# A change to a kernel

A Trainium2 kernel in raw Bass. Each change is traced through the code before it is run; then its result is given, and at the end why.

## The inputs

From the reference program:

~~~python
kernel_name = 'mk_flamingo_gated_d1_seqx_r4_573a83'
~~~

The reference program's inputs, by name, type and shape:

~~~text
x: float32 [16, 128, 256]
ctx_1024: float32 [16, 128, 256]
g_xattn: float32 [1]
g_ffn: float32 [1]
L0_xattn_Wq: float32 [256, 256]
L0_xattn_bq: float32 [256]
L0_xattn_Wk: float32 [256, 256]
L0_xattn_bk: float32 [256]
L0_xattn_Wv: float32 [256, 256]
L0_xattn_bv: float32 [256]
L0_xattn_Wo: float32 [256, 256]
L0_xattn_bo: float32 [256]
L0_ffn_Wg: float32 [256, 16]
L0_ffn_W1: float32 [16, 256, 512]
L0_ffn_b1: float32 [16, 512]
L0_ffn_W11: float32 [16, 256, 512]
L0_ffn_b11: float32 [16, 512]
L0_ffn_W2: float32 [16, 512, 256]
L0_ffn_b2: float32 [16, 256]
L0_ffn_Ws1: float32 [256, 1024]
L0_ffn_bs1: float32 [1024]
L0_ffn_Ws11: float32 [256, 1024]
L0_ffn_bs11: float32 [1024]
L0_ffn_Ws2: float32 [1024, 256]
L0_ffn_bs2: float32 [256]
~~~

## The kernel

This version passes the check below. Parts that the changes do not touch are left out, as marked.

~~~python
from contextlib import ExitStack
import concourse.bass as bass
from concourse import mybir
P = 128
F32 = mybir.dt.float32
F32R = mybir.dt.float32r
I32 = mybir.dt.int32
U32 = mybir.dt.uint32
ALU = mybir.AluOpType
ACT = mybir.ActivationFunctionType
AX = mybir.AxisListType
TILES = 16
D = 256
DC = D // P
# ... lines 15 to 21 left out
E = 16
# ... lines 23 to 29 left out
PAIRS = TILES // 2
UNITS = 4
TOKENS = TILES * P
TOPK = 2
BLOCKS = (TOPK * TOKENS + E * (P - 1)) // P
# ... lines 35 to 38 left out
ITEMS = E + 2
USLOTS = 2
WSLOTS = 3
UCOLS = 2 * DC * HID
DCOLS = HC * D
BCOLS = 2 * HID + D
# ... lines 45 to 55 stand in the diff
C_IT = C_IB + BLOCKS
CONSTS = C_IT + TILES
B_Q, B_K, B_V, B_S1, B_S11 = 0, DC, 2 * DC, 3 * DC, 3 * DC + SC
BIASES = 3 * DC + 2 * SC
def flamingo_layer(nc, x, ctx_t, attn_w, col_bias, bo, g_xattn, g_ffn, w_gate, up_w, down_w, expert_bias,
                   bs2, consts, out):
    es = ExitStack()
    with es:
        def sb(name, shape, dt=F32):
            return es.enter_context(nc.sbuf_tensor(name, shape, dt))
        def sem(name):
            return es.enter_context(nc.semaphore(name))
# ... lines 68 to 70 left out
        mid = es.enter_context(nc.psum_tensor("mid", [P, 2, 512], F32))
# ... lines 72 to 74 left out
        const = sb("const", [P, CONSTS])
        ident = const[:, C_ID:C_ID + P]
# ... lines 77 to 81 left out
        xfT_hi = sb("xfT_hi", [P, DC, TOKENS], F32R)
# ... lines 83 to 86 left out
        dring = sb("dring", [P, WSLOTS, DCOLS])
        bring = sb("bring", [P, WSLOTS, BCOLS])
        xsT_hi = sb("xsT_hi", [P, 2, D], F32R)
        xsT_lo = sb("xsT_lo", [P, 2, D], F32R)
# ... lines 91 to 97 stand in the diff
        oh = sb("oh", [P, PAD + TILES, E])
        run = sb("run", [P, 2, PAD + TILES, E])
        pre = sb("pre", [P, 2, E // 2 + E])
        pos_f = sb("pos_f", [P, TOPK, TILES])
        pos = sb("pos", [P, TOPK, TILES], U32)
        gate = sb("gate", [P, TOPK, TILES])
# ... lines 104 to 106 left out
        blk_end = sb("blk_end", [P, E], I32)
# ... lines 108 to 110 left out
        def part(cols):
# ... lines 112 to 114 left out
        kblk = part(2 * RH * CTX).rearrange("p (s h k) -> p s h k", s=2, h=RH)
        probs = part(2 * HG * CTX).rearrange("p (s h k) -> p s h k", s=2, h=HG)
        pT = part(2 * 4 * P).rearrange("p (g h q) -> p g h q", g=2, h=4)
        wqkvo = part(4 * DC * D).rearrange("p (w c n) -> p w c n", w=4, c=DC)
        vpad = part(2 * UNITS * HG * CW).rearrange("p (s u h c) -> p s u h c", s=2, u=UNITS, h=HG)
        xn = part(2 * D).rearrange("p (b n) -> p b n", b=2)
        xnT = part(DC * 2 * P).rearrange("p (c n) -> p c n", c=DC)
        ctxT = part(DC * 2 * CTX).rearrange("p (c n) -> p c n", c=DC)
        ctxT_1 = part(DC * 2 * CTX).rearrange("p (c n) -> p c n", c=DC)
        qT = part(DC * 2 * P).rearrange("p (c n) -> p c n", c=DC)
        kT = part(DC * 2 * CTX).rearrange("p (c n) -> p c n", c=DC)
        outT = part(UNITS * P).rearrange("p (u q) -> p u q", u=UNITS)
        bo_bc = part(D)
        bo_g = part(D)
        taken[0] = 0
        gshT = part(2 * HC * 512).rearrange("p (s c n) -> p s c n", s=2, c=HC)
        sil = part(2 * 512).rearrange("p (s n) -> p s n", s=2)
        rt = part(4 * TILES * E).rearrange("p (i n) -> p i n", i=4)
        blk_cmp = part(BLOCKS * E).rearrange("p (b e) -> p b e", e=E)
        taken[0] -= (4 * TILES + BLOCKS) * E
        blocks_at = taken[0]
        hb1 = part(2 * HID).rearrange("p (s n) -> p s n", s=2)
        hb11 = part(2 * HID).rearrange("p (s n) -> p s n", s=2)
        gg = part(2 * HID).rearrange("p (s n) -> p s n", s=2)
        gT = part(2 * HID).rearrange("p (s c n) -> p s c n", s=2, c=HC)
        xs = part(XBUFS * D).rearrange("p (s n) -> p s n", s=XBUFS)
        ysb = part(2 * D).rearrange("p (s n) -> p s n", s=2)
        raw = part(2 * UCOLS).rearrange("p (s n) -> p s n", s=2)
# ... lines 143 to 145 left out
        last_bank = (last, work, mid[:, 0, :], mid[:, 1, :])
        raw_first = dring[:, 1:WSLOTS, :].rearrange("p s n -> p (s n)")
        yg_a = xf_all[:, :, :].rearrange("p (t k) n -> p t k n", k=TOPK)
        yg_b = arena[:, blocks_at:blocks_at + GATHERS * TOPK * D].rearrange("p (t k n) -> p t k n", t=GATHERS, k=TOPK)
        xfs = sb("xfs", [P, 2, D])
        xfT = sb("xfT", [P, DC, 2 * P])
# ... lines 152 to 155 left out
        ve1 = sb("ve1", [P, 2])
        ve2 = sb("ve2", [P, 2])
        rs1 = sb("rs1", [P, 2])
        rs2 = sb("rs2", [P, 2])
        mhalf = sb("mhalf", [P, 1])
# ... lines 161 to 171 left out
        xfT_ready = sem("xfT_ready")
# ... lines 173 to 186 left out
        raw_first_loaded = sem("raw_first_loaded")
# ... lines 188 to 197 left out
        xfT_hi_kept = sem("xfT_hi_kept")
# ... lines 199 to 207 left out
        ln1_var = sem("ln1_var")
        ln1_rstd = sem("ln1_rstd")
# ... lines 210 to 228 left out
        heads_copied = sem("heads_copied")
        o_ps = sem("o_ps")
        o_taken = sem("o_taken")
        xf_ready = sem("xf_ready")
# ... lines 233 to 238 stand in the diff
        rank_taken = sem("rank_taken")
        table_ready = sem("table_ready")
        pos_ready = sem("pos_ready")
        gate_exp_in = sem("gate_exp_in")
# ... lines 243 to 284 left out
        LAST = PAIRS - 1
        @block.sync
        def _(sp):
            sp.dma_start(x_all[:, 0:2, :], x[:, 0:2, :]).then_inc(x_head_loaded, 16)
            sp.dma_start(const[:, :], consts).then_inc(const_loaded, 16)
# ... lines 290 to 299 left out
            sp.dma_start(wg_pad[:, :, 0:E], w_gate).then_inc(wg_loaded, 16)
            def load_raw(i):
                sp.dma_start(raw[:, i % 2, :], up_w[i]).then_inc(raw_odd if i % 2 else raw_even, 16)
            def load_down(i):
                done = w_odd if i % 2 else w_even
                sp.dma_start(dring[:, i % WSLOTS, :], down_w[i]).then_inc(done, 16)
                if 0 < i <= E:
# ... lines 307 to 315 left out
            sp.dma_start(raw_first, up_w[0]).then_inc(raw_first_loaded, 16)
# ... lines 317 to 325 left out
            sp.dma_start(raw_first, up_w[1]).then_inc(raw_odd, 16)
# ... lines 327 to 334 left out
            sp.wait_ge(scattered, 16 * TILES * TOPK)
# ... lines 336 to 338 left out
            for i in range(3, ITEMS):
# ... lines 340 to 344 left out
                else:
                    end = sp.value_load(blk_end[0:1, bass.ds(i - WSLOTS - 1, 1)], min_val=1, max_val=BLOCKS)
                    sp.wait_ge(y_ready, end)
# ... lines 348 to 353 left out
        def _(pe):
            mm, tr = nc.tensor.matmul, nc.tensor.transpose
# ... lines 356 to 427 left out
            def router(j):
                pe.wait_ge(xfT_ready, j + 1)
# ... lines 430 to 434 left out
            def pair(j, slot, ahead, ahead2, behind):
                for u in range(UNITS):
                    if behind and u == 0:
                        pe.wait_ge(lg_taken, j - 1) if not isinstance(j, int) or j > 1 else pe.wait_ge(xnT_ready, j + 2)
                        project_out(j - 1, 0)
                    if u < 2:
                        scores(j, u + 2)
                    elif ahead:
                        scores(j + 1, u - 2)
                    if behind and u == 1:
                        pe.wait_ge(kT_ready, DC * j + 2 * DC) if ahead else pe.wait_ge(o_taken, 2 * j - 1)
                        project_out(j - 1, 1)
                    if not behind and u == 0:
                        pe.wait_ge(v_copied, j + 2)
                        project_xnT(j + 1)
                    if ahead and behind and u == 2:
                        pe.wait_ge(qT_ready, DC * j + 2 * DC)
                        project_v(j + 1)
                    if ahead2 and u == 3:
                        pe.wait_ge(xfT_ready, j) if behind else pe.wait_ge(qT_ready, DC * j + 2 * DC)
                        project_xnT(j + 2)
                    transpose_probs(j, u)
                    if ahead and u == 0:
                        pe.wait_ge(o_taken, 2 * j - 1) if behind else pe.wait_ge(xnT_ready, j + 2)
                        project_k(j + 1)
                    if ahead and u == 1:
                        pe.wait_ge(o_taken, 2 * j) if behind else pe.wait_ge(kT_ready, DC * j + 2 * DC)
                        project_q(j + 1)
                    if behind and u == 2:
                        pe.wait_ge(v_copied, j + 2) if ahead else pe.wait_ge(o_taken, 2 * j)
                        transpose_xf(j - 1)
                    if behind and u == 3:
                        if ahead2:
                            pe.wait_ge(xnT_ready, j + 3)
                        router(j - 1)
                    weigh_values(j, u, slot)
            pe.wait_ge(const_loaded, 16)
            project_xnT(0, mid[:, 0, :])
# ... lines 473 to 476 left out
            project_v(0, mid[:, 1, :])
# ... lines 478 to 483 left out
            pair(0, 0, True, True, False)
            pair(1, 1, True, True, True)
            with pe.Fori(1, LAST // 2) as i:
                for q in range(2):
                    pair(2 * i + q, q, True, True, True)
            pair(LAST - 1, 0, True, False, True)
            pair(LAST, 1, False, False, True)
            def shared_up(s, c, halves=range(2)):
# ... lines 492 to 496 left out
                x_hi = [xfT_hi[:, k, GROUP * P * g:GROUP * P * (g + 1)] for k in range(DC)]
                x_lo = [xfT_lo[:, k, GROUP * P * g:GROUP * P * (g + 1)] for k in range(DC)]
                for w in halves:
                    for k in range(DC):
                        o = (w * DC + k) * HID + c * P
                        w_hi, w_lo = u_hi[:, slot, o:o + P], u_lo[:, slot, o:o + P]
                        mm(big[:, c % 2, w, :], w_hi, x_hi[k], start=(k == 0), stop=False)
                        mm(big[:, c % 2, w, :], w_hi, x_lo[k], start=False, stop=False)
                        i = mm(big[:, c % 2, w, :], w_lo, x_hi[k], start=False, stop=(k == DC - 1))
# ... lines 506 to 510 left out
            def shared_down(s, tiles=range(GROUP)):
                slot = (ITEMS - 1) % WSLOTS if s >= TILES // GROUP else 0
                for t in tiles:
# ... lines 514 to 516 left out
                    for c in range(HC):
                        if t == 0:
                            pe.wait_ge(gsh_ready, HC * s + c + 1)
                        i = mm(zbank[t % 2][:, 0:D], gshT[:, s % 2, c, t * P:(t + 1) * P], dring[:, slot, c * D:(c + 1) * D],
                               start=(c == 0), stop=(c == HC - 1))
                    i.then_inc(z_ps, 1)
            pe.wait_ge(lg_taken, LAST)
            project_out(LAST, 0)
            project_out(LAST, 1, last)
# ... lines 526 to 529 left out
            pe.wait_ge(o_taken, 2 * LAST + 2)
            transpose_xf(LAST)
            shared_up(0, 1, [1])
            router(LAST)
# ... lines 534 to 542 stand in the diff
            shared_up(1, 1)
            shared_up(1, 2)
            shared_up(1, 3)
            pe.wait_ge(w_even, 32)
            shared_down(0)
            pe.wait_ge(xfT_kept, PAIRS)
# ... lines 549 to 552 left out
            def item_of(b):
                return pe.value_load(blk_item[0:1, bass.ds(b, 1)], min_val=1, max_val=E)
            def transpose_rows(b, q):
                pe.wait_ge(xs_loaded[q], 4 * (b - q) + 16)
                if not (isinstance(b, int) and b < 1):
# ... lines 558 to 561 left out
            def up(b, p):
# ... lines 563 to 568 left out
                if not (isinstance(b, int) and b < 2):
                    pe.wait_ge(h_taken, b - 1)
                for w in range(2):
                    for k in range(DC):
                        o = (w * DC + k) * HID
                        x_hi, x_lo = xsT_hi[:, p, k * P:(k + 1) * P], xsT_lo[:, p, k * P:(k + 1) * P]
                        mm(big[:, p, w, :], x_hi, u_hi[:, slot, o:o + HID], start=(k == 0), stop=False)
                        mm(big[:, p, w, :], x_hi, u_lo[:, slot, o:o + HID], start=False, stop=False)
                        i = mm(big[:, p, w, :], x_lo, u_hi[:, slot, o:o + HID], start=False, stop=(k == DC - 1))
                i.then_inc(up_ps, 1)
            def transpose_hidden(b, p):
                pe.wait_ge(g_ready, b + 1)
                if not (isinstance(b, int) and b < 1):
                    pe.wait_ge(gT_ready, b)
                for c in range(HC):
                    i = tr(mid[:, 0, c * P:(c + 1) * P], gg[:, p, c * P:(c + 1) * P], ident)
                i.then_inc(gt_ps, 1)
            def down(b, p):
                slot = pe.snap(item_of(b) % WSLOTS)
                pe.wait_ge(gT_ready, b + 1)
                if not (isinstance(b, int) and b < 1):
                    pe.wait_ge(y_ready, b)
                for c in range(HC):
                    i = mm(mid[:, 1, 0:D], gT[:, p, c, :], dring[:, slot, c * D:(c + 1) * D], start=(c == 0), stop=(c == HC - 1))
                i.then_inc(down_ps, 1)
            pe.wait_ge(table_ready, 1)
            pe.wait_ge(rank_taken, 1)
            pe.wait_ge(z_taken, 3 * GROUP)
            def slot(n, q, rows, ahead):
                p = q % 2
                if ahead:
# ... lines 600 to 617 left out
            with pe.Fori(1, LOOPED // 4) as i:
# ... lines 619 to 629 left out
            def last_down(n):
# ... lines 631 to 638 left out
                for t in range(GROUP):
# ... lines 640 to 643 left out
                    mm(last_bank[t][:, 0:D], g_hi, w_hi, start=(c == 0), stop=False)
                    mm(last_bank[t][:, 0:D], g_hi, w_lo, start=False, stop=False)
                    i = mm(last_bank[t][:, 0:D], g_lo, w_hi, start=False, stop=(c == HC - 1))
                    if c == HC - 1:
                        i.then_inc(z_ps, 1)
                    elif t == GROUP - 1:
# ... lines 650 to 656 left out
        def _(act):
# ... lines 658 to 661 left out
            def exps(j, u):
                n = 4 * j + u
                act.wait_ge(negmax_ready, n + 1)
                if not (isinstance(n, int) and n < 2):
# ... lines 666 to 670 left out
            def copy_probs(j, u):
                n = 4 * j + u
                if not (isinstance(n, int) and n < 1):
                    act.wait_ge(av_ready, n)
                for g in range(1 if isinstance(j, int) and j == LAST and u > 0 else 2):
                    act.wait_ge(pt_ready, 2 * n + g + 1)
                    nc.scalar.activation(pT[:, g, :, :].rearrange("p h q -> p (h q)"), mid[:, g, :], ACT.Copy) \
                        .then_inc(pt_copied, 1)
            def copy_heads(j, u):
                n = 4 * j + u
# ... lines 681 to 692 stand in the diff
                        exps(j + 1, u - 2)
                    copy_heads(j, u)
                    if u == 2 and ahead2:
                        load_context(j + 2)
# ... lines 697 to 707 stand in the diff
                nc.scalar.activation(u_hi[:, 1, part], raw_first[:, part], ACT.Copy).then_inc(next_hi, 1)
            def shared_silu(s, c):
                n = HC * s + c
                o = B_S1 + HC * (s // (TILES // GROUP)) + c
# ... lines 712 to 721 left out
            def silu(b, p):
                act.wait_ge(h1_ready, b + 1)
                if isinstance(b, int) and b < 1:
# ... lines 725 to 728 left out
            def copy_hidden(b, p):
                act.wait_ge(gt_ps, b + 1)
                if not (isinstance(b, int) and b < 2):
                    act.wait_ge(down_ps, b - 1)
                nc.scalar.activation(gT[:, p, :, :].rearrange("p c n -> p (c n)"), mid[:, 0, :], ACT.Copy).then_inc(gT_ready, 1)
            def load_rows(b, q):
                act.wait_ge(xs_ps, b - XBUFS + 1)
                act.dma_start(xs[:, q, :], sorted_x[bass.ds(b * P, P), :]).then_inc(xs_loaded[q], 16)
            def store_rows(b, p):
                act.wait_ge(y_ready, b + 1)
                act.dma_start(sorted_y[bass.ds(b * P, P), :], ysb[:, p, :]).then_inc(y_st_odd if p else y_st_even, 16)
            def slot(n, q, rows, store, ahead):
                if rows:
                    load_rows(n + AHEAD, (q + AHEAD) % XBUFS)
                if ahead:
# ... lines 744 to 747 left out
            act.wait_ge(scattered, 16 * TILES * TOPK)
# ... lines 749 to 756 left out
            with act.Fori(1, LOOPED // 4) as i:
# ... lines 758 to 761 left out
            def round_hidden(n):
# ... lines 763 to 766 left out
                nc.scalar.activation(gs_hi[:, n % 2, :], gshT[:, h % 2, c, :], ACT.Copy).then_inc(gs_hi_ready, 1)
# ... lines 768 to 778 left out
        def _(dve):
# ... lines 780 to 782 left out
            def link(ins):
                links[0] += 1
                ins.then_inc(dve_step, 1)
                dve.wait_ge(dve_step, base[0] + links[0])
            def carry():
                v.memset(carrier[:, :], 0.0)
            def norm_var(src, mv, ve, b, done):
# ... lines 790 to 793 left out
                v.tensor_scalar(ve[:, b:b + 1], mv[:, b, 1:2], EPS, None, ALU.add).then_inc(done, 1)
            def ln1_stats(j, b):
                norm_var(x_all[:, 2 * j + b, :], mv1, ve1, b, ln1_var)
            def ln1_apply(j, b):
                dve.wait_ge(ln1_rstd, 2 * j + b + 1)
                if not (isinstance(j, int) and j < 1):
                    dve.wait_ge(xnT_ps, j)
                v.tensor_scalar(xn[:, b, :], x_all[:, 2 * j + b, :], mv1[:, b, 0:1], rs1[:, b:b + 1],
                                ALU.subtract, ALU.mult).then_inc(xn_ready, 1)
            def add_attention(j, b, bank=work):
# ... lines 804 to 806 left out
                v.scalar_tensor_tensor(out=x_all[:, n, :], in0=bank[:, 0:D], scalar=tanh_g[:, 0:1], in1=x_all[:, n, :],
                                       op0=ALU.mult, op1=ALU.add).then_inc(o_taken, 1)
# ... lines 809 to 812 left out
            def ln2_apply(j, b):
                n = 2 * j + b
                dve.wait_ge(ln2_rstd, n + 1)
                if not (isinstance(j, int) and j < 1):
                    dve.wait_ge(xf_kept, 32 * j)
                v.tensor_scalar(xfs[:, b, :], x_all[:, n, :], mv2[:, b, 0:1], rs2[:, b:b + 1],
                                ALU.subtract, ALU.mult).then_inc(xf_ready, 1)
# ... lines 820 to 824 left out
            def row_inv(j, u):
                n = 4 * j + u
                dve.wait_ge(exps_done, n + 1)
                if not (isinstance(n, int) and n < 2):
                    dve.wait_ge(probs_ready, n - 1)
                v.reciprocal(rinv[:, u % 2, :], rsum[:, u % 2, :]).then_inc(rinv_ready, 1)
            def normalise_upper(j, u):
                dve.wait_ge(rinv_ready, 4 * j + u + 1)
                v.tensor_tensor(probs[:, u % 2, 4:HG, :], probs[:, u % 2, 4:HG, :],
                                rinv[:, u % 2, 4:HG].unsqueeze(2).to_broadcast([P, HG - 4, CTX]), ALU.mult).then_inc(upper_ready, 1)
            def copy_upper(j, u):
                n = 4 * j + u
                dve.wait_ge(av_ready, n)
                dve.wait_ge(pt_ready, 2 * n + 2)
                v.tensor_copy(pT[:, 1, :, :].rearrange("p h q -> p (h q)"), mid[:, 1, :]).then_inc(pt_copied, 1)
            def copy_xnT(j, bank=work):
                dve.wait_ge(xnT_ps, j + 1)
                if not (isinstance(j, int) and j < 1):
                    dve.wait_ge(q_ps, j)
                v.tensor_copy(xnT.rearrange("p c n -> p (c n)"), bank[:, :]).then_inc(xnT_ready, 1)
            def copy_k(j):
                dve.wait_ge(k_ps, j + 1)
                if not (isinstance(j, int) and j < 1):
                    dve.wait_ge(kblk_ready, 4 * j)
                for m in range(DC):
                    v.tensor_scalar(kT[:, m, :], work[:, m * 2 * P:(m + 1) * 2 * P], bias[:, B_K + m:B_K + m + 1], None, ALU.add) \
                        .then_inc(kT_ready, 1)
            def copy_q(j, bank=work):
                dve.wait_ge(q_ps, j + 1)
                if not (isinstance(j, int) and j < 1):
                    dve.wait_ge(scores_ready, 4 * j)
                for m in range(DC):
                    v.tensor_scalar(qT[:, m, :], bank[:, m * 2 * P:(m + 1) * 2 * P], bias[:, B_Q + m:B_Q + m + 1], SCALE,
                                    ALU.add, ALU.mult).then_inc(qT_ready, 1)
            def copy_v(j, slot, bank=work):
                dve.wait_ge(v_ps, j + 1)
                if not (isinstance(j, int) and j < 2):
# ... lines 862 to 864 left out
            def copy_xfT(j):
                dve.wait_ge(xfT_ps, j + 1)
                if not (isinstance(j, int) and j < 1):
                    dve.wait_ge(lg_ps, j)
                    dve.wait_ge(xfT_kept, j)
                v.tensor_copy(xfT[:, :, :].rearrange("p c n -> p (c n)"), work[:, :]).then_inc(xfT_ready, 1)
            def choose_copy(j):
                dve.wait_ge(lg_ps, j + 1)
                v.tensor_copy(logits[:, :, :], work[:, 0:2 * P].rearrange("p (b e) -> p b e", b=2)[:, :, 0:E]) \
# ... lines 874 to 879 stand in the diff
                link(ins)
# ... lines 881 to 905 stand in the diff
                return ins
            def last_slot(u):
                j = LAST
                if u < 2:
                    add_attention(j - 1, u)
                if u == 0:
                    row_max(j, 2)
# ... lines 913 to 924 stand in the diff
                    ln2_apply(j - 1, 1)
                if u == 2:
                    row_inv(j, 3)
                    normalise_upper(j, 3)
                    copy_xfT(j - 1)
# ... lines 930 to 932 left out
            def pair(j, slot, ahead, behind, ahead2):
                for u in range(UNITS):
                    final = isinstance(j, int) and j == LAST
                    if final:
                        last_slot(u)
                        continue
                    if behind and u < 2:
                        add_attention(j - 1, u)
                    if ahead2 and u == 3:
                        copy_xnT(j + 2)
                    if u < 2:
                        row_max(j, u + 2)
                    elif ahead:
                        row_max(j + 1, u - 2)
                    if u < UNITS - 1:
                        row_inv(j, u + 1)
                    elif ahead:
                        row_inv(j + 1, 0)
                    if not behind and u == 0:
                        copy_xnT(j + 1)
                    if behind and u < 2:
                        ln2_stats(j - 1, u)
                    if ahead2 and u == 0:
                        ln1_stats(j + 2, 0)
                    if ahead and u < 2:
                        (copy_k, copy_q)[u](j + 1)
                    if ahead2 and u == 1:
# ... lines 960 to 975 stand in the diff
            v.memset(oh[:, 0:PAD, :], 0.0)
            v.memset(run[:, :, 0:PAD, :], 0.0)
            v.memset(pre[:, :, :], 0.0)
            v.memset(mhalf[:, :], -0.5).then_inc(half_ready, 1)
# ... lines 980 to 986 left out
            copy_xnT(0, mid[:, 0, :])
# ... lines 988 to 994 left out
            copy_v(0, 0, mid[:, 1, :])
# ... lines 996 to 999 left out
            copy_v(1, 1)
            row_inv(0, 0)
            dve.wait_ge(x_loaded, 16)
            dve.wait_ge(tanh_ready, 1)
# ... lines 1004 to 1010 stand in the diff
                    pair(2 * i + q, q, True, True, True)
            assert links[0] - before == LINKS, links[0] - before
            base[0] = (LAST // 2 - 2) * LINKS
            pair(LAST - 1, 0, True, True, False)
            pair(LAST, 1, False, True, False)
            def copy_rows(b, p):
                dve.wait_ge(xs_ps, b + 1)
                if not (isinstance(b, int) and b < 2):
# ... lines 1019 to 1022 left out
            def shared_hidden(s, chunks):
                for c in chunks:
# ... lines 1025 to 1029 left out
                    v.scalar_tensor_tensor(out=gshT[:, s % 2, c, :], in0=big[:, c % 2, 1, :], scalar=bias[:, o:o + 1],
                                           in1=sil[:, c % 2, :], op0=ALU.add, op1=ALU.mult).then_inc(gsh_ready, 1)
            def add_shared(s, tiles=range(GROUP)):
                h, g = divmod(s, TILES // GROUP)
                for t in tiles:
# ... lines 1035 to 1038 left out
                        dve.wait_ge(combined, min(tile + 1, TILES - GROUP - 1) if g == 2 else tile + 1)
                    bank = last_bank[t] if h > 0 else zbank[t % 2]
                    v.scalar_tensor_tensor(out=x_all[:, tile, :], in0=bank[:, 0:D], scalar=tanh_g[:, 1:2],
                                           in1=x_all[:, tile, :], op0=ALU.mult, op1=ALU.add).then_inc(z_taken, 1)
                    dve.wait_ge(z_taken, n + 1)
# ... lines 1044 to 1058 stand in the diff
                return rt[:, i, :].rearrange("p (t e) -> p t e", t=TILES)
            ROUND = float(1 << 23)
            AT = E // 2
            dve.wait_ge(totals_ps, 1)
            link(v.tensor_scalar(cnt[:, 0, :], mid[:, 1, 0:E], P / 2 - 0.5, 1.0 / P, ALU.add, ALU.mult))
            link(v.tensor_scalar(cnt[:, 1, :], cnt[:, 0, :], ROUND, None, ALU.add))
            link(v.tensor_scalar(pre[:, 0, AT:], cnt[:, 1, :], -ROUND, 1.0, ALU.add, ALU.max))
            cur, step = 0, 1
            while step < E:
                link(v.tensor_tensor(pre[:, 1 - cur, AT:], pre[:, cur, AT:], pre[:, cur, AT - step:AT + E - step], ALU.add))
# ... lines 1069 to 1079 stand in the diff
            v.tensor_copy(pos[:, :, :], pos_f[:, :, :]).then_inc(pos_ready, 1)
            shared_hidden(1, [0])
            v.tensor_copy(blk_end[:, :], ends)
            link(v.tensor_tensor(blk_cmp[:, :, :], ends.unsqueeze(1).to_broadcast([P, BLOCKS, E]),
                                 const[:, C_IB:C_IB + BLOCKS].unsqueeze(2).to_broadcast([P, BLOCKS, E]), ALU.is_le))
            link(v.tensor_reduce(blk_f[:, :], blk_cmp[:, :, :], AX.X, ALU.add))
            v.tensor_scalar(blk_item[:, :], blk_f[:, :], float(E - 1), 1.0, ALU.min, ALU.add).then_inc(table_ready, 1)
            def next_lo(n):
                part = slice(n * UCOLS // NEXT_PIECES, (n + 1) * UCOLS // NEXT_PIECES)
                dve.wait_ge(next_hi, n + 1)
                return v.tensor_tensor(u_lo[:, 1, part], raw_first[:, part], u_hi[:, 1, part], ALU.subtract)
            next_lo(0)
            for n in range(1, NEXT_PIECES):
                shared_hidden(1, [n])
                ins = next_lo(n)
            ins.then_inc(split_done, 1)
# ... lines 1096 to 1105 left out
            link(v.tensor_scalar(gtmp[:, 2, :], gtmp[:, 1, :], 1.0, None, ALU.add))
            link(v.reciprocal(gtmp[:, 0, :], gtmp[:, 2, :]))
            link(v.tensor_scalar(gate[:, 0, :], gtmp[:, 0, :], tanh_g[:, 1:2], None, ALU.mult))
            v.tensor_tensor(gate[:, 1, :], gate[:, 0, :], gtmp[:, 1, :], ALU.mult).then_inc(gates_ready, 1)
            def slot_of(b):
                item = dve.value_load(blk_item[0:1, bass.ds(b, 1)], min_val=1, max_val=E)
                return dve.snap(item % WSLOTS)
            def add_biases(b, p):
                slot = slot_of(b)
                dve.wait_ge(up_ps, b + 1)
                if not (isinstance(b, int) and b < 2):
                    dve.wait_ge(s_ready, b - 1)
                    dve.wait_ge(g_ready, b - 1)
                v.tensor_tensor(hb1[:, p, :], big[:, p, 0, :], bring[:, slot, 0:HID], ALU.add).then_inc(h1_ready, 1)
                v.tensor_tensor(hb11[:, p, :], big[:, p, 1, :], bring[:, slot, HID:2 * HID], ALU.add).then_inc(h_taken, 1)
            def hidden(b, p):
                dve.wait_ge(s_ready, b + 1)
                dve.wait_ge(h_taken, b + 1)
                if not (isinstance(b, int) and b < 2):
                    dve.wait_ge(gt_ps, b - 1)
                v.tensor_tensor(gg[:, p, :], last[:, :], hb11[:, p, :], ALU.mult).then_inc(g_ready, 1)
            def add_out_bias(b, p):
                slot = slot_of(b)
                dve.wait_ge(down_ps, b + 1)
                if not (isinstance(b, int) and b < 2):
                    dve.wait_ge(y_st_odd if p else y_st_even, 8 * (b - p))
                v.tensor_tensor(ysb[:, p, :], mid[:, 1, 0:D], bring[:, slot, 2 * HID:BCOLS], ALU.add).then_inc(y_ready, 1)
            dve.wait_ge(table_ready, 1)
            def slot(n, q, rows, ahead):
                p = q % 2
                if ahead:
# ... lines 1137 to 1139 left out
                if ahead:
# ... lines 1141 to 1151 left out
            with dve.Fori(1, LOOPED // 4) as i:
# ... lines 1153 to 1164 left out
            def combine(t):
                n, yg = t % GATHERS, yg_b if t >= GATHERS else yg_a
                dve.wait_ge(gathered[t // GROUP], 32 * GROUP)
                link(v.scalar_tensor_tensor(out=x_all[:, t, :], in0=yg[:, n, 0, :], scalar=gate[:, 0, t:t + 1], in1=x_all[:, t, :],
                                            op0=ALU.mult, op1=ALU.add))
                v.scalar_tensor_tensor(out=x_all[:, t, :], in0=yg[:, n, 1, :], scalar=gate[:, 1, t:t + 1], in1=x_all[:, t, :],
                                       op0=ALU.mult, op1=ALU.add).then_inc(combined, 1)
# ... lines 1172 to 1190 left out
                    combine(TILES - 2)
                if h > 0 and c == 1 and n not in (9, 13):
                    add_shared(3 + h)
            add_shared(7)
# ... lines 1195 to 1205 stand in the diff
                    pool.wait_ge(xf_ready, 2 * j)
                g.tensor_tensor(rs2[:, b:b + 1], ve2[:, b:b + 1], mhalf[:, :], ALU.pow).then_inc(ln2_rstd, 1)
            def spread_keys(j, u):
                b, m = divmod(u, 2)
# ... lines 1210 to 1212 left out
                if not (isinstance(n, int) and n < 2):
                    pool.wait_ge(scores_ready, n - 1)
                g.tensor_tensor(kblk[:, u % 2, :, :],
                                kT[:, m, b * CTX:(b + 1) * CTX].unsqueeze(1).to_broadcast([P, RH, CTX]),
                                head_mask[:, :].unsqueeze(2).to_broadcast([P, RH, CTX]), ALU.mult) \
                    .then_inc(kblk_ready, 1)
            def bias_x(j):
                pool.wait_ge(xn_ready, 2 * j + 2)
                rows = x_all[:, bass.ds(2 * j, 2), :]
                g.tensor_tensor(rows, rows, bo_g.unsqueeze(1).to_broadcast([P, 2, D]), ALU.add).then_inc(x_biased, 1)
            def normalise(j, u):
                n = 4 * j + u
                pool.wait_ge(rinv_ready, n + 1)
                heads = 4 if isinstance(j, int) and j == LAST and u > 0 else HG
# ... lines 1227 to 1238 stand in the diff
                pool.wait_ge(hi_done, before + 1)
# ... lines 1240 to 1249 stand in the diff
                        normalise(j, u + 1)
                    elif ahead:
# ... lines 1252 to 1273 stand in the diff
            spread_keys(0, 0)
            spread_keys(0, 1)
            spread_keys(0, 2)
            pool.wait_ge(bo_loaded, 16)
            pool.wait_ge(tanh_ready, 1)
# ... lines 1279 to 1293 stand in the diff
            pool.wait_ge(zeroed, 16 * ZDMAS)
            for t in range(TILES):
                for k in range(TOPK):
                    g.indirect_dma_start(out=sorted_x, out_offset=bass.IndirectOffsetOnAxis(ap=pos[:, k, t:t + 1], axis=0),
                                         in_=xf_all[:, t, :], in_offset=None).then_inc(scattered, 16)
                if t % GROUP == GROUP - 1:
                    pool.wait_ge(scattered, 16 * TOPK * (t + 1))
# ... lines 1301 to 1303 left out
            split(PIECES, raw[:, 0, :], 0, 0, 1)
            pool.wait_ge(table_ready, 1)
            def split_expert(i, slot):
                pool.wait_ge(raw_odd if slot else raw_even, 8 * i + (8 if slot else 0))
                end = pool.value_load(blk_end[0:1, bass.ds(i - USLOTS - 1, 1)], min_val=1, max_val=BLOCKS)
                pool.wait_ge(up_ps, end)
                g.tensor_tensor(pool_mark[:, :], mhalf[:, :], mhalf[:, :], ALU.mult)
                split(PIECES + i - 2, raw[:, slot, :], slot, 0, 1)
            with pool.Fori(0, (E - 2) // 2) as i:
# ... lines 1313 to 1316 left out
            g.tensor_tensor(bs2_bc[:, :], bs2_bc[:, :], tanh_g[:, 1:2].to_broadcast([P, D]), ALU.mult).then_inc(bs2_ready, 1)
            pool.wait_ge(bs2_ready, 1)
            pool.wait_ge(z_taken, TILES)
            for t in range(0, TILES, GROUP):
                rows = x_all[:, t:t + GROUP, :]
                g.tensor_tensor(rows, rows, bs2_bc[:, :].unsqueeze(1).to_broadcast([P, GROUP, D]), ALU.add).then_inc(bs2_added, 1)
# ... lines 1323 to 1329 left out
            for t in range(TILES):
                yg = yg_b if t >= GATHERS else yg_a
                for k in range(TOPK):
                    g.indirect_dma_start(out=yg[:, t % GATHERS, k, :], out_offset=None, in_=sorted_y,
                                         in_offset=bass.IndirectOffsetOnAxis(ap=pos[:, k, t:t + 1], axis=0)) \
                        .then_inc(gathered[t // GROUP], 16)
                if t % GROUP == GROUP - 1:
                    pool.wait_ge(gathered[t // GROUP], 16 * TOPK * GROUP)
def kernel(x, ctx_1024, g_xattn, g_ffn, L0_xattn_Wq, L0_xattn_bq, L0_xattn_Wk, L0_xattn_bk, L0_xattn_Wv, L0_xattn_bv,
# ... lines 1339 to 1350 left out
    def expert_rows(w):
        w = np.asarray(w)
        return w.reshape(E, w.shape[1] // P, P, w.shape[2]).transpose(0, 2, 1, 3).reshape(E, P, -1)
    expert_up = np.concatenate([expert_rows(w) for w in (L0_ffn_W1, L0_ffn_W11)], axis=2)
    halves = [slice(h * HID, (h + 1) * HID) for h in range(HALVES)]
# ... lines 1356 to 1363 left out
    consts[:, C_TRI:C_TRI + P] = i[:, None] < i[None, :]
    consts[:, C_ONE:C_ONE + P] = 1
    consts[:, C_HM:C_HM + HG] = i[:, None] // DH == np.arange(HG)[None, :]
    consts[:, C_IE:C_IE + E] = np.arange(E)
    consts[:, C_IB:C_IB + BLOCKS] = np.arange(BLOCKS)
    consts[:, C_IT:C_IT + TILES] = np.arange(TILES) * P
    ins = {
        "x": np.asarray(x).transpose(1, 0, 2),
        "ctx_t": np.asarray(ctx_1024).reshape(PAIRS, 2 * CTX, DC, P).transpose(0, 3, 2, 1),
# ... lines 1373 to 1386 left out
~~~

## The check

Each version is built for the chip and then run in the instruction-level simulator with its race detector on. The run must end, and the outputs must be finite and agree with the reference within bounds. A version can fail by a data race, a semaphore race, a deadlock, NaN or inf, wrong values, a read of memory that it has not written, or a refusal by the build. The simulator fills memory that was never written with NaN and refuses most reads of bytes that still belong to an earlier tile.

## Change 1, to the kernel above

~~~diff
--- before.py
+++ after.py
@@ -45,11 +45,11 @@
 ZROWS = WSLOTS * DCOLS // D
 ZDMAS = -(-BLOCKS // ZROWS)
 GROUP = 4
-PIECES = UNITS * (PAIRS - 4)
+PIECES = 2 * (PAIRS - 4)
 GATHERS = 8
 NEXT_PIECES = 4
 PAD = TILES // 2
-EARLY = 2 * (PAIRS - 3)
+EARLY = 2 * (PAIRS - 1)
 C_ID, C_TRI, C_ONE, C_HM = 0, P, 2 * P, 3 * P
 C_IE = C_HM + HG
 C_IB = C_IE + E
@@ -91,7 +91,7 @@
         logits = sb("logits", [P, 2, E])
         top8 = sb("top8", [P, 2, 8])
         idx8 = sb("idx8", [P, 2, 8], U32)
-        idxf = sb("idxf", [P, TOPK, 2])
+        idxf = sb("idxf", [P, TOPK, TILES])
         chosen = sb("chosen", [P, TOPK, TILES, E])
         top2 = sb("top2", [P, TOPK, TILES])
         cnt = sb("cnt", [P, 2, E])
@@ -233,6 +233,8 @@
         xf_kept = sem("xf_kept")
         lg_ps = sem("lg_ps")
         lg_taken = sem("lg_taken")
+        choice_ready = sem("choice_ready")
+        choice_kept = sem("choice_kept")
         onehots_ready = sem("onehots_ready")
         rank_ps = sem("rank_ps")
         totals_ps = sem("totals_ps")
@@ -534,9 +536,7 @@
             shared_up(0, 2)
             pe.wait_ge(onehots_ready, 1)
             mm(mid[:, 1, 0:E], const[:, C_ONE:C_ONE + P], run[:, 0, PAD + TILES - 1, :], start=True, stop=True).then_inc(totals_ps, 1)
-            mm(mid[:, 0, 0:TILES * E], const[:, C_TRI:C_TRI + P], oh[:, PAD:, :].rearrange("p t e -> p (t e)"), start=True, stop=False)
-            mm(mid[:, 0, 0:TILES * E], const[:, C_ONE:C_ONE + P], run[:, 0, PAD - 1:PAD + TILES - 1, :].rearrange("p t e -> p (t e)"),
-               start=False, stop=True).then_inc(rank_ps, 1)
+            mm(mid[:, 0, 0:E], const[:, C_TRI:C_TRI + P], run[:, 0, PAD + TILES - 1, :], start=True, stop=True).then_inc(rank_ps, 1)
             shared_up(0, 3)
             pe.wait_ge(xfT_kept, 4)
             shared_up(1, 0)
@@ -681,12 +681,17 @@
                 act.wait_ge(av_ready, n + 1)
                 nc.scalar.activation(outT[:, u, :], last[:, 0:P], ACT.Identity, bias=bias[:, B_V + u % 2:B_V + u % 2 + 1]) \
                     .then_inc(heads_copied, 1)
+            def round_xfT(j):
+                act.wait_ge(xfT_ready, j + 1)
+                nc.scalar.activation(xfT_hi[:, :, bass.ds(2 * P * j, 2 * P)], xfT[:, :, :], ACT.Copy).then_inc(xfT_hi_kept, 1)
             def load_context(j):
                 act.wait_ge(v_ps, j)
                 act.dma_start(ctxT, ctx_t[j]).then_inc(ctx_loaded, 16)
-            def pair(j, ahead, ahead2):
+            def pair(j, ahead, ahead2, behind2):
                 for u in range(UNITS):
                     copy_probs(j, u)
+                    if behind2 and u == 0:
+                        round_xfT(j - 2)
                     if u < 2:
                         exps(j, u + 2)
                     elif ahead:
@@ -697,11 +702,12 @@
             act.wait_ge(bias_loaded, 16)
             exps(0, 0)
             exps(0, 1)
-            pair(0, True, True)
-            with act.Fori(1, LAST - 1) as j:
-                pair(j, True, True)
-            pair(LAST - 1, True, False)
-            pair(LAST, False, False)
+            pair(0, True, True, False)
+            pair(1, True, True, False)
+            with act.Fori(2, LAST - 1) as j:
+                pair(j, True, True, True)
+            pair(LAST - 1, True, False, True)
+            pair(LAST, False, False, True)
             act.wait_ge(raw_odd, 16)
             for n in range(NEXT_PIECES):
                 part = slice(n * UCOLS // NEXT_PIECES, (n + 1) * UCOLS // NEXT_PIECES)
@@ -874,6 +880,8 @@
                     .then_inc(lg_taken, 1)
             def choose(j):
                 dve.wait_ge(lg_taken, j + 1)
+                if not (isinstance(j, int) and j < 1):
+                    dve.wait_ge(choice_kept, j if not isinstance(j, int) else min(j, LAST - 1))
                 carry()
                 for b in range(2):
                     ins = v.max(top8[:, b, :], logits[:, b, :])
@@ -881,25 +889,26 @@
                 carry()
                 for b in range(2):
                     ins = v.max_index(idx8[:, b, :], top8[:, b, :], logits[:, b, :])
-                link(ins)
-                v.tensor_copy(top2[:, :, bass.ds(2 * j, 2)], top8[:, :, 0:TOPK].rearrange("p b k -> p k b"))
-                link(v.tensor_copy(idxf[:, :, :], idx8[:, :, 0:TOPK].rearrange("p b k -> p k b")))
-                link(v.tensor_tensor(chosen[:, :, bass.ds(2 * j, 2), :],
-                                     const[:, C_IE:C_IE + E].unsqueeze(1).unsqueeze(1).to_broadcast([P, TOPK, 2, E]),
-                                     idxf[:, :, :].unsqueeze(3).to_broadcast([P, TOPK, 2, E]), ALU.is_equal))
+                ins.then_inc(choice_ready, 1)
+            def take_choice(j):
+                dve.wait_ge(choice_ready, j + 1)
+                v.tensor_copy(top2[:, :, 2 * j:2 * j + 2], top8[:, :, 0:TOPK].rearrange("p b k -> p k b"))
+                link(v.tensor_copy(idxf[:, :, 2 * j:2 * j + 2], idx8[:, :, 0:TOPK].rearrange("p b k -> p k b")))
             def marks(first, end):
-                return v.tensor_tensor(oh[:, PAD + first:PAD + end, :], chosen[:, 0, first:end, :], chosen[:, 1, first:end, :], ALU.add)
+                link(v.tensor_tensor(chosen[:, :, first:end, :],
+                                     const[:, C_IE:C_IE + E].unsqueeze(1).unsqueeze(1).to_broadcast([P, TOPK, end - first, E]),
+                                     idxf[:, :, first:end].unsqueeze(3).to_broadcast([P, TOPK, end - first, E]), ALU.is_equal))
+                link(v.tensor_tensor(oh[:, PAD + first:PAD + end, :], chosen[:, 0, first:end, :], chosen[:, 1, first:end, :], ALU.add))
             def count_early():
-                link(marks(0, EARLY))
                 src, cur, step = oh, 1, 1
                 while step < EARLY:
                     link(v.tensor_tensor(run[:, cur, PAD:PAD + EARLY, :], src[:, PAD:PAD + EARLY, :],
                                          src[:, PAD - step:PAD + EARLY - step, :], ALU.add))
                     src, cur, step = run[:, cur], 1 - cur, 2 * step
                 assert cur == 1
-            def count(j):
-                link(marks(2 * j, 2 * j + 2))
-                for t in (2 * j, 2 * j + 1):
+            def count_last():
+                marks(EARLY, TILES)
+                for t in range(EARLY, TILES):
                     ins = v.tensor_tensor(run[:, 0, PAD + t, :], run[:, 0, PAD + t - 1, :], oh[:, PAD + t, :], ALU.add)
                     if t < TILES - 1:
                         link(ins)
@@ -913,12 +922,12 @@
                     row_inv(j, 1)
                     normalise_upper(j, 1)
                     ln2_stats(j - 1, 0)
-                    count(j - 2)
                     row_max(j, 3)
                     row_inv(j, 2)
                     normalise_upper(j, 2)
+                    copy_upper(j, 1)
                     ln2_apply(j - 1, 0)
-                else:
+                elif u > 1:
                     copy_upper(j, u)
                 if u == 1:
                     ln2_stats(j - 1, 1)
@@ -960,16 +969,14 @@
                         ln1_stats(j + 2, 1)
                     if behind and u < 2:
                         ln2_apply(j - 1, u)
-                    if isinstance(j, int) and j == LAST - 1 and u == 1:
-                        count_early()
                     if ahead2 and u == 1:
                         ln1_apply(j + 2, 0)
                     if ahead and behind and u == 2:
                         copy_v(j + 1, 1 - slot)
+                    if behind and u == 2:
+                        copy_xfT(j - 1)
                     if ahead2 and u == 2:
                         ln1_apply(j + 2, 1)
-                    if behind and u == 2:
-                        copy_xfT(j - 1)
                     if behind and u == 3:
                         choose_copy(j - 1)
                         choose(j - 1)
@@ -1004,7 +1011,7 @@
             pair(0, 0, True, False, True)
             pair(1, 1, True, True, True)
             before = links[0]
-            LINKS = 2 * (2 * 2 + 2 * 2 + 4)
+            LINKS = 2 * (2 * 2 + 2 * 2 + 1)
             with dve.Fori(1, LAST // 2) as i:
                 base[0] = (i - 1) * LINKS
                 for q in range(2):
@@ -1044,15 +1051,19 @@
             for b in range(2):
                 add_attention(LAST, b, last if b else work)
                 ln2_stats(LAST, b)
-            count(LAST - 1)
+            take_choice(LAST - 1)
             for b in range(2):
                 ln2_apply(LAST, b)
+            dve.wait_ge(choice_kept, LAST - 1)
+            marks(0, EARLY)
             shared_hidden(0, [0])
             copy_xfT(LAST)
+            count_early()
             shared_hidden(0, [1])
             choose_copy(LAST)
             choose(LAST)
-            count(LAST).then_inc(onehots_ready, 1)
+            take_choice(LAST)
+            count_last().then_inc(onehots_ready, 1)
             v.tensor_tensor(gtmp[:, 0, :], top2[:, 1, :], top2[:, 0, :], ALU.subtract).then_inc(gate_exp_in, 1)
             shared_hidden(0, [2])
             def r3(i):
@@ -1069,11 +1080,11 @@
                 cur, step = 1 - cur, 2 * step
             ends, starts = pre[:, cur, AT:], pre[:, cur, AT - 1:AT + E - 1]
             dve.wait_ge(rank_ps, 1)
-            ins = v.scalar_tensor_tensor(out=r3(0), in0=starts.unsqueeze(1).to_broadcast([P, TILES, E]), scalar=float(P),
-                                         in1=mid[:, 0, 0:TILES * E].rearrange("p (t e) -> p t e", t=TILES), op0=ALU.mult, op1=ALU.add)
-            ins.then_inc(rank_taken, 1)
+            v.scalar_tensor_tensor(out=cnt[:, 0, :], in0=starts, scalar=float(P), in1=mid[:, 0, 0:E], op0=ALU.mult, op1=ALU.add) \
+                .then_inc(rank_taken, 1)
             shared_hidden(0, [3])
             dve.wait_ge(rank_taken, 1)
+            link(v.tensor_tensor(r3(0), run[:, 0, PAD - 1:PAD + TILES - 1, :], cnt[:, 0, :].unsqueeze(1).to_broadcast([P, TILES, E]), ALU.add))
             prod = rt[:, 1:1 + TOPK, :].rearrange("p k (t e) -> p k t e", t=TILES)
             link(v.tensor_tensor(prod, chosen[:, :, :, :], r3(0).unsqueeze(1).to_broadcast([P, TOPK, TILES, E]), ALU.mult))
             link(v.tensor_reduce(pos_f[:, :, :].rearrange("p k t -> p (k t)"), prod.rearrange("p k t e -> p (k t) e"), AX.X, ALU.add))
@@ -1195,11 +1206,12 @@
         @block.gpsimd
         def _(pool):
             g = nc.gpsimd
-            def rstd1(j, b):
-                pool.wait_ge(ln1_var, 2 * j + b + 1)
+            def rstd1(j, tiles=slice(0, 2)):
+                pool.wait_ge(ln1_var, 2 * j + tiles.stop)
                 if not (isinstance(j, int) and j < 1):
                     pool.wait_ge(xn_ready, 2 * j)
-                g.tensor_tensor(rs1[:, b:b + 1], ve1[:, b:b + 1], mhalf[:, :], ALU.pow).then_inc(ln1_rstd, 1)
+                n = tiles.stop - tiles.start
+                g.tensor_tensor(rs1[:, tiles], ve1[:, tiles], mhalf[:, :].to_broadcast([P, n]), ALU.pow).then_inc(ln1_rstd, n)
             def rstd2(j, b):
                 pool.wait_ge(ln2_var, 2 * j + b + 1)
                 if not (isinstance(j, int) and j < 1):
@@ -1227,12 +1239,19 @@
                 g.tensor_tensor(probs[:, u % 2, 0:heads, :], probs[:, u % 2, 0:heads, :],
                                 rinv[:, u % 2, 0:heads].unsqueeze(2).to_broadcast([P, heads, CTX]), ALU.mult).then_inc(probs_ready, 1)
             def keep_xfT(j):
-                pool.wait_ge(xfT_ready, j + 1)
                 part = bass.ds(2 * P * j, 2 * P)
-                g.tensor_tensor(xfT_hi[:, :, part], xfT[:, :, :], const[:, C_ONE:C_ONE + 1].unsqueeze(2).to_broadcast([P, DC, 2 * P]),
-                                ALU.mult).then_inc(xfT_hi_kept, 1)
+                if isinstance(j, int) and j >= LAST - 1:
+                    pool.wait_ge(xfT_ready, j + 1)
+                    g.tensor_tensor(xfT_hi[:, :, part], xfT[:, :, :],
+                                    const[:, C_ONE:C_ONE + 1].unsqueeze(2).to_broadcast([P, DC, 2 * P]),
+                                    ALU.mult).then_inc(xfT_hi_kept, 1)
                 pool.wait_ge(xfT_hi_kept, j + 1)
                 g.tensor_tensor(xfT_lo[:, :, part], xfT[:, :, :], xfT_hi[:, :, part], ALU.subtract).then_inc(xfT_kept, 1)
+            def keep_choice(j):
+                pool.wait_ge(choice_ready, j + 1)
+                part = bass.ds(2 * j, 2)
+                g.tensor_copy(top2[:, :, part], top8[:, :, 0:TOPK].rearrange("p b k -> p k b"))
+                g.tensor_copy(idxf[:, :, part], idx8[:, :, 0:TOPK].rearrange("p b k -> p k b")).then_inc(choice_kept, 1)
             def split(before, source, slot, part, parts):
                 n = bass.ds(part * (UCOLS // parts), UCOLS // parts)
                 g.tensor_copy(u_hi[:, slot, n], source[:, n]).then_inc(hi_done, 1)
@@ -1240,10 +1259,15 @@
                 ins = g.tensor_tensor(u_lo[:, slot, n], source[:, n], u_hi[:, slot, n], ALU.subtract)
                 if isinstance(part, int) and part == parts - 1:
                     ins.then_inc(split_done, 1)
-            def pair(j, ahead, behind, ahead2, split_first=None):
+            def pair(j, ahead, behind, ahead2, behind2, split_first=False):
+                def piece(n):
+                    pool.wait_ge(raw_first_loaded, 16)
+                    split(2 * (j - 2) + n, raw_first, 0, 2 * (j - 2) + n, PIECES)
                 for u in range(UNITS):
                     if u == 0:
                         spread_keys(j, UNITS - 1)
+                        if split_first:
+                            piece(0)
                     elif ahead:
                         spread_keys(j + 1, u - 1)
                     if u < UNITS - 1:
@@ -1252,22 +1276,20 @@
                         normalise(j + 1, 0)
                     if behind and u < 2:
                         rstd2(j - 1, u)
+                    if behind2 and u == 0:
+                        keep_xfT(j - 2)
+                        keep_choice(j - 2)
                     if ahead2 and u == 1:
-                        for b in range(2):
-                            rstd1(j + 2, b)
+                        rstd1(j + 2)
                     if u == 2:
                         bias_x(j)
-                    if behind and u == 3:
-                        keep_xfT(j - 1)
-                    if split_first == 0:
-                        pool.wait_ge(raw_first_loaded, 16)
-                        split(UNITS * (j - 2) + u, raw_first, 0, UNITS * (j - 2) + u, PIECES)
+                        if split_first:
+                            piece(1)
             pool.wait_ge(half_ready, 1)
             g.memset(dring[:, :, :], 0.0).then_inc(xs_zero, 1)
             for b in range(2):
-                rstd1(0, b)
-            for b in range(2):
-                rstd1(1, b)
+                rstd1(0, slice(b, b + 1))
+            rstd1(1)
             pool.wait_ge(const_loaded, 16)
             g.tensor_tensor(head_mask[:, :], const[:, C_HM:C_HM + RH], const[:, C_HM + RH:C_HM + HG], ALU.add).then_inc(mask_ready, 1)
             pool.wait_ge(mask_ready, 1)
@@ -1279,15 +1301,17 @@
             g.tensor_tensor(bo_g, bo_bc, tanh_g[:, 0:1].to_broadcast([P, D]), ALU.mult).then_inc(bo_ready, 1)
             normalise(0, 0)
             pool.wait_ge(bo_ready, 1)
-            pair(0, True, False, True)
-            pair(1, True, True, True)
+            pair(0, True, False, True, False)
+            pair(1, True, True, True, False)
             with pool.Fori(2, LAST - 2) as j:
-                pair(j, True, True, True, 0)
-            pair(LAST - 2, True, True, True, 0)
-            pair(LAST - 1, True, True, False)
-            pair(LAST, False, True, False)
+                pair(j, True, True, True, True, True)
+            pair(LAST - 2, True, True, True, True, True)
+            pair(LAST - 1, True, True, False, True)
+            pair(LAST, False, True, False, True)
+            keep_xfT(LAST - 1)
             for b in range(2):
                 rstd2(LAST, b)
+            pool.wait_ge(onehots_ready, 1)
             keep_xfT(LAST)
             pool.wait_ge(pos_ready, 1)
             pool.wait_ge(xf_kept, 16 * TILES)
~~~

### Trace

1. Hunks in order.
- Constants: PIECES goes from 16 to 2*(8-4)=8, EARLY from 10 to 2*(8-1)=14.
- idxf grows from [P,2,2] to [P,2,16].
- Two new semaphores: choice_ready and choice_kept.
- PE: the rank product now goes into `mid[:, 0, 0:E]`, reading TRI and `run[:, 0, PAD+15]`.
- ACT: `round_xfT(j-2)` at u 0 writes xfT_hi and increments xfT_hi_kept; pair(1) is peeled.
- DVE: choose is split into choose and take_choice; marks, count_early and count_last change.
- last_slot: `copy_upper(j, 1)` moves into u 0. In pair, copy_xfT goes before `ln1_apply(j+2, 1)`.
- LINKS goes to 2*(4+4+1). The tail is reordered and the rank arithmetic uses cnt and run.
- Pool: rstd1 covers two columns; keep_xfT and keep_choice run two pairs late; two split pieces per pair; an onehots_ready wait precedes keep_xfT(LAST).

2. Split pieces. Four HC chunks of 128 give HID=512, so UCOLS=2*2*512=2048 and a piece is 256 columns. Pool split pairs are j=2,3,4 (Fori to 5) and 5. Parts 2*(j-2)+n run 0,1 | 2,3 | 4,5 | 6,7. The hi_done wait is before+1, so 1 to 8. Part 7 is an int with j=5, hence split_done fires once. The later `split(PIECES, ...)` expects 9, which follows 8.

3. Prefix counts, EARLY=14. Steps 1,2,4,8: oh→run1, run1→run0, run0→run1, run1→run0, and cur ends at 1 as asserted. The furthest look-back is PAD-8=0, inside the zeroed pad. count_last does t=14 (linked) and t=15 (returned, increments onehots_ready).

4. Does the smaller rank still give unique positions? With `C_TRI` set where i<j, the matmul gives for partition p the sum over p'<p of that partition's count over all 16 tiles. Adding `run[:, 0, PAD - 1:PAD + TILES - 1, :]` adds the same partition's earlier tiles. The pair is a rank in partition-major order, unique per expert and below the total. Rows of a block come in another order, but scatter and gather share pos, so results stand. cnt[:,0] was last read by the linked cnt[:,1] line; the new write increments rank_taken, DVE waits for it, then r3(0) is linked. run[:,0,PAD-1] is zero from the memset.

5. Links per loop trip. choose keeps one link (after max); max_index now increments choice_ready. Two pairs then give 2*(4+4+1)=18, matching LINKS, given that the old formula charged four for choose.

6. choice_kept and top8/idx8 reuse. DVE pair(j) runs choose(j-1), waiting for choice_kept j-1, which is keep_choice(j-2) in Pool pair(j) u 0.
- First: choose(0) has no wait; choose(1) needs 1, from Pool pair(2).
- Middle: choose(4), in pair 5, needs 4, from keep_choice(3) there.
- Last: choose(6) needs 6, from keep_choice(5) in Pool pair(7); choose(7) needs min(7,6)=6.
Pool itself waits choice_ready j-1, set in DVE pair(j-1). No cycle. Tiles 12–15 are copied by take_choice(6) and (7) on DVE. marks(0,14) stands after the wait for 6 and the linked idxf copy, so all 14 columns are written. The call of choose(6) lies in lines left out; the removed `count(LAST - 1)` needed the same result.

7. keep_choice increments only on its second copy. Does the top2 copy finish by then? The Trainium skill's TensorE page describes GpSimd as strict FIFO per Q7 core, and the second completes only when all eight cores have drained, each after its share of the first. Both copies use the same partitions. The uint32 to fp32 copy is SBUF to SBUF.

8. Is logits overwritten while max_index reads it, now that its link is gone? choose_copy(j+1) comes after the next pair's ln2_stats links on the same in-order queue, which wait on later completions. For the last, take_choice(6) waits choice_ready 7. Covered.

9. xfT chain. ACT pairs 2..7 round j=0..5 (increments 1..6); Pool does 6 and 7. Can two engines' increments on xfT_hi_kept be confused? Pool waits for 6 in keep_xfT(5) before its own seventh, so the orders are fixed. copy_xfT(j-1) in DVE pair(j) u 2 waits xfT_kept j-1, from Pool pair(j) u 0, whose earlier work (normalise(j,1), rstd2(j-1,0)) needs only DVE u 0. ACT's read of xfT ends before Pool's lo subtraction, so the overwrite is covered for both readers.

10. keep_xfT(7) behind onehots_ready. onehots needs router(7), which needs copy_xfT(7), which needs xfT_kept 7, from keep_xfT(6), placed earlier. PE's wait for 8 stands after the rank matmul, and its wait for 4 is met in Pool pair(5). No cycle shows.

11. copy_upper(7,1), moved earlier: waits av_ready 29 and pt_ready 60. PE reaches transpose_probs(7,1) after o_taken 13 (add_attention(6,0), earlier in u 0), scores(7,3), and the upper and lower normalise of (7,1), the former already issued and the latter in Pool u 0. ln2_apply(6,0), now behind it, is first needed by transpose_xf(6) at u 2. pT[:,1] is free since av_ready 29 marks weigh_values(7,0).

12. copy_xfT before ln1_apply(j+2,1): PE's transpose_xf(j-1) at u 2 waits v_copied j+2, given by copy_v just before; project_xnT(j+2) comes at u 3. Safe.

13. rstd1 on two columns: for j+2 it waits ln1_var 2j+6, from ln1_stats(j+2,1) at DVE u 1, ahead of the ln1_apply that needs it. The initial rstd1(1) waits ln1_var 4; the DVE prologue there is left out. `then_inc(ln1_rstd, n)` uses 2 on a compute instruction. The Trainium skill's overview says compute semaphores increment by 1; is a 2 refused? That line reads as a rule, yet the printed kernel only lets waits be ≥, and the total stays 2 per pair. Nothing printed shows a refusal, so some doubt remains.

14. Piece(0) moved ahead of normalise in pair 2 waits raw_first_loaded; SP lines before that load are left out, and no printed line ties it to Pool's later work.

15. Weighing: counts, ranks and reuse all close. The riskiest new access is Pool's late read of top8 and idx8, closed by `dve.wait_ge(choice_kept, ...)` in choose. Remaining doubts are the increment of 2 and the unseen prologue. The forecast is a pass.

Verdict before the run: it passes the check (chance of passing: 80 in 100).

### Result

The version passed the check. It also gave the right result on a Trainium2 chip.

## Why change 1 passed

A near version deadlocked:

~~~text
DeadlockException: Deadlock detected!
simulate(): machine quiescent with 13 timeline(s) still parked — deadlock:
  Core 0: PL waits for DVE, DVE waits for SP, SP waits for PL.
  The program has branches, so an instruction said to be still to come may never run.
  Core 0: PL is stuck at I-7196 (EventSemaphore, just before kernel.py:1245): onehots_ready (Sem171) is 0 and must be >= 1. DVE I-5655 (TensorTensor, kernel.py:912) would add 1, but comes 28 instructions after I-5609, where DVE is stuck.
  Core 0: DVE is stuck at I-5609 (TensorScalarPtr, kernel.py:824): xf_kept (Sem166) is 192 and must be >= 224. SP I-108 (DMACopy, kernel.py:324) would add 16, but comes 1 instruction af
~~~

From that version to this one:

~~~diff
--- before.py
+++ after.py
@@ -1304,6 +1304,7 @@
             pair(0, True, False, True, False)
             pair(1, True, True, True, False)
-            with pool.Fori(2, LAST - 1) as j:
+            with pool.Fori(2, LAST - 2) as j:
                 pair(j, True, True, True, True, True)
+            pair(LAST - 2, True, True, True, True, True)
             pair(LAST - 1, True, True, False, True)
             pair(LAST, False, True, False, True)
~~~

The easiest break is the single `split_done` increment for the up weights in `raw_first`, `up_w[0]`, which belong to the shared layer's first half. `split` adds it only under `if isinstance(part, int) and part == parts - 1`.

PIECES is 8 and `piece(n)` passes part `2 * (j - 2) + n`, so the last part, 7, belongs to j=5 with n=1. The line that keeps this right is `pair(LAST - 2, True, True, True, True, True)`. Outside the loop j is the Python int 5, part is 7, and the increment is built.

The near version ran the same j=2 to 5 inside `pool.Fori(2, LAST - 1)`. There j is a register, the test is false, and this split adds nothing. All eight pieces were still computed.

The message fits. DVE stands at xf_kept 192 of 224, the wait `32 * j` of `ln2_apply` for j=7. SP waits for Pool one instruction before the DMA that would raise xf_kept. Pool waits at onehots_ready, which DVE adds 28 instructions later. The printed message breaks off before naming SP's semaphore. It is likely `split_done`, guarding the reload `sp.dma_start(raw_first, up_w[1])`; the waits before that line are left out. The deciding rule, an int part, comes from the code.

The trace in hindsight. The forecast was right. Step 2 decided it: "Part 7 is an int with j=5, hence split_done fires once." Recounted, parts run 0 to 7 for j=2 to 5, the hi_done waits are 1 to 8, and 9 follows. The closing step ranked top8 and idx8 as riskiest, while the near run points to step 2's line.

The LINKS total of 18, the choice_kept values, and copy_upper's 29 and 60 recount correctly.

The result settles step 13's doubt: an increment of 2 on ln1_rstd is accepted by the build, the simulator and the chip run. Steps 6, 13 and 14 touched left-out lines: the call of choose(6), the DVE prologue, and SP before the raw_first load. The pass shows no deadlock there.

To carry over. When loop trips move into or out of a device loop, check every `isinstance(..., int)` guard in the body: an increment reserved for the last trip is built only if that trip has a Python index.
